# A change to a kernel

A Trainium2 kernel in Tile. Each change is traced through the code before it is run; then its result is given, and at the end why.

## The inputs

From the reference program:

~~~python
kernel_name = 'mk_adj_resnorm_d2_adj_1024_38a92d'
def setup_inputs(seed: int = 0):
    np.random.seed(seed)
    _w = jnp.asarray
    def _rec_inputs():
        import jax
        import jax.numpy as jnp
        _gk = jax.random.key(seed)
        x = -0.0003929 + 0.9999 * jax.random.normal(jax.random.fold_in(_gk, 1), (32, 512, 1024), jnp.float32)
        _w = (1.0 + jnp.arange(512, dtype=jnp.float32)) ** -0.5
        _w = _w / _w.mean()
        _pij = jnp.clip(0.0625 * _w[:, None] * _w[None, :], 0.0, 1.0)
        _a = jax.random.uniform(jax.random.fold_in(_gk, 2), (512, 512)) < _pij
        _a = jnp.logical_or(_a, jnp.swapaxes(_a, -1, -2))
        _a = jnp.logical_or(_a, jnp.eye(512, dtype=bool))
        _af = _a.astype(jnp.float32)
        _af = _af * jax.random.uniform(jax.random.fold_in(_gk, 3), (512, 512), jnp.float32, 0.05, 0.198159)
        adj = _af
        return x, adj
    x, adj = _rec_inputs()
    def _L0_gnn_setup():
        import jax, jax.numpy as jnp
        import numpy as np
        NEG_SLOPE = 0.01
        key = jax.random.key(seed)
        k1, k2, k3, k4, k5 = jax.random.split(key, 5)
        B, C, N, O = (32, 512, 1024, 512)
        x = jax.random.normal(k1, (B, C, N), dtype=jnp.float32)
        wq = jax.random.normal(k2, (C,), dtype=jnp.float32) * (1.0 / np.sqrt(C))
        wk = jax.random.normal(k3, (C,), dtype=jnp.float32) * (1.0 / np.sqrt(C))
        wm = jax.random.normal(k4, (O, C), dtype=jnp.float32) * (1.0 / np.sqrt(C))
        bm = jax.random.normal(k5, (O,), dtype=jnp.float32) * 0.01
        return {'x': x, 'wq': wq, 'wk': wk, 'wm': wm, 'bm': bm}
    _L0_gnn_all = _L0_gnn_setup()
    _L0_gnn_in = {k: v for k, v in _L0_gnn_all.items() if k in ('wq', 'wk', 'bm', )}
    del _L0_gnn_all
    def _L1_gnn_setup():
        import jax, jax.numpy as jnp
        import numpy as np
        DIM = 199
        K_HOP = 3
        def _khop_support(n, k):
            A = np.eye(n, dtype=np.float64)
            idx = np.arange(n)
            A[idx, (idx + 1) % n] = 1.0
            A[(idx + 1) % n, idx] = 1.0
            S = np.linalg.matrix_power(A, k)
            return (S > 0).astype(np.float32)
        key = jax.random.key(seed)
        kx, kk = jax.random.split(key)
        batch, n, f = (256, DIM, 1024)
        x = jax.random.normal(kx, (batch, n, f), dtype=jnp.float32)
        support = jnp.asarray(_khop_support(n, K_HOP))
        limit = float(np.sqrt(6.0 / (n + n)))
        kernel = jax.random.uniform(kk, (n, n), minval=-limit, maxval=limit, dtype=jnp.float32)
        bias = jnp.zeros((f,), dtype=jnp.float32)
        return {'x': x, 'support': support, 'kernel': kernel, 'bias': bias}
    _L1_gnn_all = _L1_gnn_setup()
    _L1_gnn_in = {k: v for k, v in _L1_gnn_all.items() if k in ('bias', )}
    del _L1_gnn_all
    return {
        "x": x,
        "adj": adj,
        "L0_gnn_wq": _L0_gnn_in["wq"],
        "L0_gnn_wk": _L0_gnn_in["wk"],
        "L0_gnn_bm": _L0_gnn_in["bm"],
        "L1_gnn_bias": _L1_gnn_in["bias"],
    }
~~~

## The kernel

This version passes the check below.

~~~python
from contextlib import ExitStack
import concourse.bass as bass
import concourse.tile as tile
from concourse import mybir
from concourse.masks import make_identity
from concourse._compat import with_exitstack
F32 = mybir.dt.float32
BF16 = mybir.dt.bfloat16
I8 = mybir.dt.int8
U32 = mybir.dt.uint32
AF = mybir.ActivationFunctionType
ALU = mybir.AluOpType
AX = mybir.AxisListType
NEG_SLOPE = 0.01
EPS = 1e-5
TINY = 2.0**-126
FAR = -1e30
@with_exitstack
def gat_gcn_resnorm_kernel(
    ctx: ExitStack,
    tc: tile.TileContext,
    x: bass.AP,
    adj: bass.AP,
    wq: bass.AP,
    wk: bass.AP,
    bm: bass.AP,
    bias: bass.AP,
    out: bass.AP,
):
    nc = tc.nc
    P = 128
    B, C, N = x.shape
    CT = C // P
    NT = N // P
    H = 512
    NH = N // H
    CE = C // 2 + 1
    ZW = C + 2
    G = P // 2
    RH = 60
    R = 2 * RH
    NB = N // R + 1
    LAST = N - (NB - 1) * R
    TL = 48
    NS = 2 * ((NB - 1) * RH + TL)
    const = ctx.enter_context(tc.tile_pool(name="const", bufs=1))
    xpool = ctx.enter_context(tc.tile_pool(name="xpool", bufs=12))
    tpool = ctx.enter_context(tc.tile_pool(name="tpool", bufs=2))
    gpool = ctx.enter_context(tc.tile_pool(name="gpool", bufs=1))
    ypool = ctx.enter_context(tc.tile_pool(name="ypool", bufs=4))
    vpool = ctx.enter_context(tc.tile_pool(name="vpool", bufs=4))
    junk = ctx.enter_context(tc.tile_pool(name="junk", bufs=1))
    small = ctx.enter_context(tc.tile_pool(name="small", bufs=3))
    ps_mm = ctx.enter_context(tc.tile_pool(name="ps_mm", bufs=3, space=bass.MemoryType.PSUM))
    ps_t = ctx.enter_context(tc.tile_pool(name="ps_t", bufs=1, space=bass.MemoryType.PSUM))
    dram = ctx.enter_context(tc.tile_pool(name="dram", bufs=1, space=bass.MemoryType.DRAM))
    ident = const.tile([P, P], F32, name="ident")
    make_identity(nc, ident)
    mhalf = const.tile([P, 1], F32, name="mhalf")
    nc.vector.memset(mhalf, -0.5)
    adj_sb = const.tile([P, CT, C], F32, name="adj_sb")
    nc.sync.dma_start(out=adj_sb, in_=adj.rearrange("(r p) c -> p r c", p=P))
    wq_sb = const.tile([P, CT], F32, name="wq_sb")
    nc.scalar.dma_start(out=wq_sb, in_=wq.rearrange("(t p) -> p t", p=P))
    wk_sb = const.tile([P, CT], F32, name="wk_sb")
    nc.scalar.dma_start(out=wk_sb, in_=wk.rearrange("(t p) -> p t", p=P))
    bm_sb = const.tile([P, CT], F32, name="bm_sb")
    nc.scalar.dma_start(out=bm_sb, in_=bm.rearrange("(t p) -> p t", p=P))
    bias_bc = const.tile([P, N], F32, name="bias_bc")
    nc.scalar.dma_start(out=bias_bc, in_=bias.partition_broadcast(P))
    tri = const.tile([P, 2, G], F32, name="tri")
    nc.vector.memset(tri, 1.0)
    for half in range(2):
        p0 = half * G
        nc.gpsimd.affine_select(
            out=tri[p0 : p0 + G, 0, :], in_=tri[p0 : p0 + G, 0, :], pattern=[[-2, G]],
            compare_op=ALU.is_ge, fill=0.0, base=half * RH, channel_multiplier=1,
        )
        nc.gpsimd.affine_select(
            out=tri[p0 : p0 + G, 1, :], in_=tri[p0 : p0 + G, 1, :], pattern=[[2, G]],
            compare_op=ALU.is_ge, fill=0.0, base=-2 - half * RH, channel_multiplier=-1,
        )
    nc.vector.memset(tri[:, :, 0:1], 1.0)
    for row, i in ((0, 0), (G, 1)):
        nc.vector.memset(tri[row : row + 1, i, :], 1.0)
        nc.vector.memset(tri[row : row + 1, 1 - i, :], 0.0)
    el = const.tile([P, 2], F32, name="el")
    nc.vector.memset(el[:, 0:1], 1.0)
    nc.vector.memset(el[:, 1:2], NEG_SLOPE)
    nc.vector.memset(el[0:1, :], 0.0)
    nc.vector.memset(el[G : G + 1, :], 0.0)
    nel = const.tile([P, 2], F32, name="nel")
    nc.vector.tensor_scalar(nel, el, -1.0, None, ALU.mult)
    first = const.tile([P, 2 * N - P], BF16, name="first")
    nc.vector.memset(first, TINY)
    nc.gpsimd.affine_select(
        out=first, in_=first, pattern=[[-1, 2 * N - P]], compare_op=ALU.is_ge,
        fill=0.0, base=N - P - 1, channel_multiplier=1,
    )
    zrow = const.tile([P, NT, ZW], F32, name="zrow")
    zs = const.tile([P, NB, ZW], F32, name="zs")
    nc.vector.memset(zs, 0.0)
    nc.vector.memset(zs[:, :, 0:1], FAR)
    nc.vector.memset(zs[:, :, C + 1 : ZW], 1.0)
    for row in (0, G):
        nc.vector.memset(zs[row : row + 1, :, C + 1 : ZW], 0.0)
    xs = {}
    def load(b, ct):
        xt = xpool.tile([P, N], F32, name=f"x_{b}_{ct}", tag="x")
        nc.sync.dma_start(out=xt, in_=x[b, ct * P : (ct + 1) * P, :])
        xs.setdefault(b, []).append(xt)
    for b in range(3):
        for ct in range(CT):
            load(b, ct)
    tdb = [dram.tile([3 * NS, ZW], F32, name=f"td{i}", tag=f"td{i}") for i in range(2)]
    for td in tdb:
        nc.sync.dma_start(
            out=td.rearrange("(s u) c -> s u c", u=3)[N:NS, 0, :], in_=zs[P + N - NS : P, 0, :]
        )
        odd = td.rearrange("(s w u) c -> s w (u c)", w=2, u=3)
        for r in range(0, NS // 2, P):
            n = min(P, NS // 2 - r)
            nc.sync.dma_start(
                out=odd[r : r + n, 1, ZW : 3 * ZW],
                in_=zs[0:n, 0:2, :].rearrange("p j c -> p (j c)"),
            )
    wmT = const.tile([P, CT, ZW], F32, name="wmT")
    for ct in range(CT):
        pt = ps_mm.tile([P, C], F32, name=f"pt_{ct}", tag="mm")
        for ot in range(CT):
            nc.tensor.transpose(
                pt[:, ot * P : (ot + 1) * P], adj_sb[:, ot, ct * P : (ct + 1) * P], ident
            )
        if ct % 2:
            nc.scalar.copy(wmT[:, ct, 1 : C + 1], pt)
        else:
            nc.vector.tensor_copy(wmT[:, ct, 1 : C + 1], pt)
    nc.vector.tensor_copy(wmT[:, :, 0], wq_sb)
    nc.vector.tensor_copy(wmT[:, :, C + 1], wk_sb)
    w1 = adj_sb
    nc.vector.tensor_tensor(w1, adj_sb, adj_sb, ALU.mult)
    for ct in range(CT):
        nc.vector.tensor_tensor(
            w1[:, ct, ct * P : (ct + 1) * P], w1[:, ct, ct * P : (ct + 1) * P], ident, ALU.add
        )
    info = {}
    ys = {}
    vs = {}
    ranks = {}
    due = {}
    gs = {}
    us = {}
    ops = {}
    zps = {}
    tabs = {}
    tds = {}
    mixes = {}
    bws = {}
    def project(b, nt, part):
        xb = xs[b]
        if part == 0:
            zps[b, nt] = ps_mm.tile([P, 2, H], F32, name=f"zp_{b}_{nt}", tag="mm")
        zp = zps[b, nt]
        for ct in range(part * CT // 2, (part + 1) * CT // 2):
            for h in range(2):
                nc.tensor.matmul(
                    zp[:, h, 0:CE],
                    xb[ct][:, nt * P : (nt + 1) * P],
                    wmT[:, ct, h * CE : (h + 1) * CE],
                    start=(ct == 0),
                    stop=(ct == CT - 1),
                )
        if part == 1:
            nc.scalar.copy(
                zrow[:, nt, :].rearrange("p (h c) -> p h c", h=2), zps.pop((b, nt))[:, :, 0:CE]
            )
    def spread(b):
        qb = ps_mm.tile([P, N], F32, name=f"qb_{b}", tag="mm")
        for nt in range(NT):
            nc.tensor.transpose(
                qb[:, nt * P : (nt + 1) * P], zrow[:, nt, 0:1].to_broadcast([P, P]), ident
            )
        qs = junk.tile([P, N], F32, name=f"qs_{b}", tag="qs")
        nc.scalar.copy(qs, qb)
        kc = small.tile([P, NT], F32, name=f"kc_{b}", tag="kc")
        nc.vector.tensor_copy(kc, zrow[:, :, C + 1])
        nc.vector.memset(zrow[:, :, C + 1], 1.0)
        td = tdb[b % 2]
        rank = small.tile([P, NT], F32, name=f"rank_{b}", tag="rank")
        ranki = small.tile([P, NT], U32, name=f"ranki_{b}", tag="ranki")
        sgn = small.tile([P, NT], F32, name=f"sgn_{b}", tag="sgn")
        qmax = small.tile([P, 1], F32, name=f"qmax_{b}", tag="qmax")
        bw = small.tile([P, 2], F32, name=f"bw_{b}", tag="bw")
        ranks[b] = (rank, ranki)
        tds[b] = td
        bws[b] = bw
        info[b] = (qs, kc, sgn, qmax)
    def place(b, nt):
        rank, ranki = ranks[b]
        qs = info[b][0]
        o = N - P - nt * P
        lt = junk.tile([P, N], I8, name=f"lt_{b}_{nt}", tag="lt")
        nc.vector.scalar_tensor_tensor(
            lt, qs, zrow[:, nt, 0:1], first[:, o : o + N],
            ALU.subtract, ALU.is_lt, accum_out=rank[:, nt : nt + 1],
        )
        nc.vector.tensor_scalar(ranki[:, nt : nt + 1], rank[:, nt : nt + 1], 3.0, None, ALU.mult)
    def send(b, nt):
        td, ranki = tds[b], ranks[b][1]
        sc = nc.gpsimd.indirect_dma_start(
            out=td[:, :],
            out_offset=bass.IndirectOffsetOnAxis(ap=ranki[:, nt : nt + 1], axis=0),
            in_=zrow[:, nt, :],
            in_offset=None,
            bounds_check=3 * N - 3,
            oob_is_err=False,
        )
        tc.declare_no_dep(sc.ins, group=f"sc_{b}", reason="ranks are distinct")
        tc.add_to_no_dep_group(f"sc_{b}", sc.ins)
    def order(b, nt):
        place(b, nt)
        send(b, nt)
    def top(b):
        qs, kc, sgn, qmax = info[b]
        nc.vector.tensor_reduce(qmax, qs, AX.X, ALU.max)
        nc.vector.tensor_scalar(bws[b], nel, qmax, None, ALU.mult)
    def count(b, nt):
        qs, kc, sgn, qmax = info[b]
        sg = junk.tile([P, N], I8, name=f"sg_{b}_{nt}", tag="sg")
        nc.scalar.activation(
            sg, qs, AF.Sign, bias=kc[:, nt : nt + 1], accum_out=sgn[:, nt : nt + 1]
        )
    def share(b):
        qs, kc, sgn, qmax = info[b]
        half = small.tile([P, NT], U32, name=f"half_{b}", tag="half")
        nc.vector.tensor_scalar(half, sgn, -0.25, 0.25 * N - 0.25, ALU.mult, ALU.add)
        idx = small.tile([P, NT], U32, name=f"idx_{b}", tag="idx")
        nc.vector.tensor_scalar(idx, half, 2.0, None, ALU.mult)
        t = small.tile([P, 2, NT], F32, name=f"tk_{b}", tag="tk")
        nc.vector.tensor_scalar(t[:, 0, :], kc, qmax, 0.0, ALU.add, ALU.min)
        nc.vector.tensor_scalar(t[:, 1, :], kc, qmax, 0.0, ALU.add, ALU.max)
        tl = small.tile([P, NT], F32, name=f"tl_{b}", tag="tl")
        nc.vector.scalar_tensor_tensor(tl, t[:, 0, :], NEG_SLOPE, t[:, 1, :], ALU.mult, ALU.add)
        ac = small.tile([P, NT, 3], F32, name=f"ac_{b}", tag="ac")
        nc.scalar.activation(ac[:, :, 1], t[:, 0, :], AF.Exp, scale=1.0 - NEG_SLOPE)
        nc.scalar.activation(ac[:, :, 2], t[:, 1, :], AF.Exp, scale=NEG_SLOPE - 1.0)
        info[b] = (idx, ac, kc, tl)
    def fetch(b):
        zd = tds[b].rearrange("(s u) c -> s u c", u=3)
        full = zd[0 : (NB - 1) * R, 0, :].rearrange("(j q p) c -> q p j c", q=2, p=RH)
        for half in range(2):
            r = (NB - 1) * R + half * RH
            n = min(RH, N - r)
            nc.sync.dma_start(
                out=zs[half * G + 1 : half * G + 1 + n, NB - 1, :], in_=zd[r : r + n, 0, :]
            )
        for j0, j1 in ((0, 2), (NB - 2, NB - 1), (2, NB - 2)):
            for half in range(2):
                nc.sync.dma_start(
                    out=zs[half * G + 1 : half * G + 1 + RH, j0:j1, :],
                    in_=full[half, :, j0:j1, :],
                )
    def weigh(b, part):
        bw = bws[b]
        if part == 0:
            w = small.tile([P, 2, NB], F32, name=f"w_{b}", tag="w")
            lt = junk.tile([P, 2, NB, G], F32, name=f"lw_{b}", tag="lw")
            tabs[b] = (lt, w)
        lt, w = tabs[b]
        some = ((NB - 2, NB), (0, 2)) if part == 0 else ((0, NB - 2), (2, NB))
        for i, (j0, j1) in enumerate(some):
            nc.scalar.activation(
                w[:, i, j0:j1], zs[:, j0:j1, 0], AF.Exp,
                bias=bw[:, i : i + 1], scale=el[:, i : i + 1],
            )
        for i, (j0, j1) in enumerate(some):
            nc.vector.tensor_tensor(
                lt[:, i, j0:j1],
                tri[:, i, :].unsqueeze(1).to_broadcast([P, j1 - j0, G]),
                w[:, i, j0:j1].unsqueeze(2).to_broadcast([P, j1 - j0, G]),
                ALU.mult,
            )
    def table(b, step):
        lt, td = tabs[b][0], tds[b].rearrange("(s w u) c -> s w u c", w=2, u=3)
        tp = ps_t.tile([P, 2, H], F32, name=f"tp_{b}_{step}", tag="t")
        js = (NB - 1 - step, step)
        for h in range(2):
            for i, j in enumerate(js):
                nc.tensor.matmul(
                    tp[i * G : (i + 1) * G, h, 0:CE], lt[:, i, j, :],
                    zs[:, j, h * CE : (h + 1) * CE], start=True, stop=True,
                )
        ts = tpool.tile([P, ZW], F32, name=f"ts_{b}_{step}", tag="ts")
        nc.scalar.copy(ts.rearrange("p (h c) -> p h c", h=2), tp[:, :, 0:CE])
        for i, j in enumerate(js):
            to = j - 1 + 2 * i
            if 0 <= to < NB and i == 0:
                nc.gpsimd.tensor_copy(zs[0:1, to, 1:ZW], ts[0:1, 1:ZW])
            elif 0 <= to < NB:
                nc.scalar.copy(zs[G : G + 1, to, 1:ZW], ts[G : G + 1, 1:ZW])
        for i, j in enumerate(js):
            n = RH if j < NB - 1 else TL
            nc.sync.dma_start(
                out=td[j * RH : j * RH + n, 0, 1 + i, :], in_=ts[i * G + 1 : i * G + 1 + n, :]
            )
    def pick(b, mt):
        idx = info[b][0]
        if mt == 0:
            gs[b] = gpool.tile([P, NT, 3 * ZW], F32, name=f"g_{b}", tag="g")
        nc.gpsimd.indirect_dma_start(
            out=gs[b][:, mt, :],
            out_offset=None,
            in_=tds[b].rearrange("(s u) c -> s (u c)", u=3),
            in_offset=bass.IndirectOffsetOnAxis(ap=idx[:, mt : mt + 1], axis=0),
            bounds_check=N,
            oob_is_err=False,
        )
    def shares(b, k0=0, k1=NT):
        idx, ac, kc, tl = info[b]
        if k0 == 0:
            g = gs.pop(b).rearrange("p k (u c) -> p k u c", u=3)
            ra = small.tile([P, NT, 3], F32, name=f"ra_{b}", tag="ra")
            mixes[b] = (g, ra)
        g, ra = mixes[b]
        n, ks = k1 - k0, slice(k0, k1)
        t = small.tile([P, NT], F32, name=f"s_{b}_{k0}", tag="s")[:, 0:n]
        den = small.tile([P, NT], F32, name=f"den_{b}_{k0}", tag="den")[:, 0:n]
        nc.vector.tensor_tensor(t, g[:, ks, 0, 0], kc[:, ks], ALU.add)
        nc.vector.scalar_tensor_tensor(t, t, NEG_SLOPE, t, ALU.mult, ALU.max)
        nc.vector.tensor_tensor(t, t, tl[:, ks], ALU.subtract)
        nc.scalar.activation(ac[:, ks, 0], t, AF.Exp)
        nc.vector.tensor_tensor(ra[:, ks], g[:, ks, :, C + 1], ac[:, ks], ALU.mult)
        nc.vector.tensor_reduce(den, ra[:, ks], AX.X, ALU.add)
        nc.vector.reciprocal(den, den)
        nc.vector.tensor_tensor(
            ra[:, ks], ac[:, ks], den.unsqueeze(2).to_broadcast([P, n, 3]), ALU.mult
        )
    def scale(b, some):
        g, ra = mixes[b]
        for k in some:
            u = g[:, k, 1, 1 : C + 1]
            nc.scalar.activation(u, u, AF.Copy, scale=ra[:, k, 1:2])
    def gain(b, some):
        g, ra = mixes[b]
        for k in some:
            u = g[:, k, 1, 1 : C + 1]
            for i in (2, 0):
                nc.vector.scalar_tensor_tensor(
                    u, g[:, k, i, 1 : C + 1], ra[:, k, i : i + 1], u, ALU.mult, ALU.add
                )
            us.setdefault(b, []).append(u)
    def stats(key, t):
        who = "_".join(str(i) for i in key)
        st = small.tile([P, NH, 6], F32, name=f"st_{who}", tag="st")
        for h in range(NH):
            nc.vector.bn_stats(st[:, h, :], t[:, h * H : (h + 1) * H])
        mv = small.tile([P, 2], F32, name=f"mv_{who}", tag="mv")
        nc.vector.bn_aggr(mv, st)
        due[key] = [t, mv]
    def root(*key):
        mv = due[key][1]
        rs = small.tile([P, 1], F32, name="rs_" + "_".join(str(i) for i in key), tag="rs")
        nc.gpsimd.tensor_scalar(rs, mv[:, 1:2], EPS, None, ALU.add)
        nc.gpsimd.tensor_tensor(rs, rs, mhalf, ALU.pow)
        due[key].append(rs)
    def shift(*key):
        t, mv, rs = due[key]
        nb = small.tile([P, 1], F32, name="nb_" + "_".join(str(i) for i in key), tag="nb")
        nc.vector.scalar_tensor_tensor(nb, mv[:, 0:1], -1.0, rs, ALU.mult, ALU.mult)
        due[key].append(nb)
    def apply(*key):
        t, mv, rs, nb = due.pop(key)
        nc.scalar.activation(t, t, AF.Identity, bias=nb, scale=rs)
    def turn(b, ot):
        ub = us[b]
        op = ps_mm.tile([P, N], F32, name=f"op_{b}_{ot}", tag="mm")
        for mt in range(NT):
            nc.tensor.transpose(
                op[:, mt * P : (mt + 1) * P], ub[mt][:, ot * P : (ot + 1) * P], ident
            )
        t = ypool.tile([P, N], F32, name=f"y_{b}_{ot}", tag="y")
        nc.scalar.activation(t, op, AF.Relu, bias=bm_sb[:, ot : ot + 1])
        ys.setdefault(b, []).append(t)
    def join(b, ot):
        if ot > 0:
            shift(0, b, ot - 1)
        t = ys[b][ot]
        nc.vector.tensor_tensor(t, t, xs[b][ot], ALU.add)
        stats((0, b, ot), t)
        if ot > 0:
            apply(0, b, ot - 1)
    def layer1(b, mt, h, cts=range(CT)):
        yt = ys[b]
        if (b, mt) not in ops:
            ops[b, mt] = ps_mm.tile([P, N], F32, name=f"o1_{b}_{mt}", tag="mm")
        for ct in cts:
            nc.tensor.matmul(
                ops[b, mt][:, h * H : (h + 1) * H],
                w1[:, ct, mt * P : (mt + 1) * P],
                yt[ct][:, h * H : (h + 1) * H],
                start=(ct == 0),
                stop=(ct == CT - 1),
            )
    def layer1g(b, mts, ct):
        for mt in mts:
            for h in range(NH):
                layer1(b, mt, h, (ct,))
    def stats1(b, mt):
        t = vpool.tile([P, N], F32, name=f"v_{b}_{mt}", tag="v")
        nc.vector.tensor_tensor(t, ops.pop((b, mt)), bias_bc, ALU.add)
        stats((1, b, mt), t)
        vs[b, mt] = t
    def store(b, mt):
        nc.sync.dma_start(out=out[b, mt * P : (mt + 1) * P, :], in_=vs.pop((b, mt)))
    def last(b, mt):
        op = ops.pop((b, mt))
        t = vpool.tile([P, N], F32, name=f"v_{b}_{mt}", tag="v")
        st = small.tile([P, NH, 6], F32, name=f"st_1_{b}_{mt}", tag="st")
        mv = small.tile([P, 2], F32, name=f"mv_1_{b}_{mt}", tag="mv")
        halves = [slice(h * H, (h + 1) * H) for h in range(NH)]
        for h, some in enumerate(halves):
            nc.vector.tensor_tensor(t[:, some], op[:, some], bias_bc[:, some], ALU.add)
            nc.vector.bn_stats(st[:, h, :], t[:, some])
            if h == 0:
                shift(1, b, mt - 1)
                apply(1, b, mt - 1)
                store(b, mt - 1)
        nc.vector.bn_aggr(mv, st)
        due[1, b, mt] = [t, mv]
        root(1, b, mt)
        shift(1, b, mt)
        t, mv, rs, nb = due.pop((1, b, mt))
        nc.scalar.activation(t[:, halves[0]], t[:, halves[0]], AF.Identity, bias=nb, scale=rs)
        nc.vector.tensor_scalar(
            t[:, halves[1]], t[:, halves[1]], rs, nb, ALU.mult, ALU.add
        )
        for some in halves:
            nc.sync.dma_start(out=out[b, mt * P : (mt + 1) * P, some], in_=t[:, some])
    def begin():
        for z in range(NT):
            project(0, z, 0)
            project(0, z, 1)
        spread(0)
        for nt in range(NT):
            order(0, nt)
        top(0)
        fetch(0)
        for z in range(NT):
            project(1, z, 0)
            project(1, z, 1)
            count(0, z)
        share(0)
        weigh(0, 0)
        weigh(0, 1)
        spread(1)
        for z in range(NT):
            project(2, z, 0)
            if 2 * z < NB:
                table(0, 2 * z)
            if z < NT // 2:
                order(1, 2 * z)
            project(2, z, 1)
            if 2 * z + 1 < NB:
                table(0, 2 * z + 1)
            if z < NT // 2:
                order(1, 2 * z + 1)
            if z == NT // 2:
                for mt in range(NT):
                    pick(0, mt)
                top(1)
                fetch(1)
            if z >= NT // 2:
                for nt in range(3 * z - 12, min(3 * z - 9, NT)):
                    count(1, nt)
        spread(2)
        share(1)
    def opening():
        place(2, 0)
        weigh(1, 0)
        place(2, 1)
        place(2, 2)
        table(1, 0)
        table(1, 1)
        weigh(1, 1)
        shares(0, 0, NT // 2)
        for k in range(NT // 2):
            scale(0, [k])
            gain(0, [k])
            if k % 2:
                table(1, 2 + k // 2)
        shares(0, NT // 2, NT)
        for k in range(NT // 2, NT):
            scale(0, [k])
            gain(0, [k])
            if k % 2:
                table(1, 2 + k // 2)
        for nt in range(3):
            send(2, nt)
        for ot in range(CT):
            turn(0, ot)
            if ot < NB - 6:
                table(1, 6 + ot)
            join(0, ot)
            root(0, 0, ot)
            load(3, ot)
        shift(0, 0, CT - 1)
        apply(0, 0, CT - 1)
        for mt in range(NT):
            pick(1, mt)
        for nt in range(3, NT):
            place(2, nt)
            send(2, nt)
        for nt in range(NT):
            count(2, nt)
        top(2)
        fetch(2)
        for ct in range(CT):
            layer1g(0, range(CT - 1), ct)
        for mt in range(CT - 1):
            stats1(0, mt)
            root(1, 0, mt)
        for ct in range(CT):
            layer1g(0, (CT - 1,), ct)
        shares(1, 0, NT // 2)
        scale(1, range(NT // 2))
        gain(1, range(NT // 2))
    def slot(s):
        new, mid, old = s + 2, s + 1, s - 1
        tz, oz = NT // 2, NT // 2 - 1
        for z in range(NT):
            step, ot = 2 * (z - tz), z - oz
            project(new, z, 0)
            if z == 0:
                for mt in range(CT - 1):
                    shift(1, old, mt)
                stats1(old, CT - 1)
            if step >= 0:
                table(mid, step)
            if ot == 0:
                turn(s, ot)
            if 0 < ot <= CT:
                root(0, s, ot - 1)
            project(new, z, 1)
            if z == 0:
                root(1, old, CT - 1)
                shares(s, NT // 2, NT)
                apply(1, old, 0)
            if z == 1:
                scale(s, (4, 5))
                gain(s, (4, 5))
                shift(1, old, CT - 1)
                apply(1, old, 1)
            if z == 2:
                weigh(mid, 0)
                weigh(mid, 1)
                scale(s, (6, 7))
                gain(s, (6, 7))
                apply(1, old, 2)
            if 0 < ot < CT:
                turn(s, ot)
            if step >= 0:
                table(mid, step + 1)
            if 0 <= ot < CT:
                join(s, ot)
            if z == 3:
                share(mid)
                apply(1, old, CT - 1)
            if ot == CT:
                shift(0, s, CT - 1)
                apply(0, s, CT - 1)
            if z < CT:
                store(old, z)
            if new + 1 < B and 0 < ot <= CT:
                load(new + 1, ot - 1)
        spread(new)
        layer1(s, 0, 0, range(0, CT // 2))
        table(mid, NB - 1)
        layer1(s, 0, 0, range(CT // 2, CT))
        for h in range(CT * NH):
            if h > 0:
                layer1(s, h // NH, h % NH)
            if h < 3:
                for nt in range(3 * h, min(3 * h + 3, NT)):
                    place(new, nt)
                    count(new, nt)
                    if h == 0:
                        send(new, nt)
            if h == 2:
                for mt in range(NT):
                    pick(mid, mt)
                for nt in range(3, NT):
                    send(new, nt)
                stats1(s, 0)
                root(1, s, 0)
                top(new)
                fetch(new)
            if h == 4:
                stats1(s, 1)
                root(1, s, 1)
            if h == 6:
                stats1(s, 2)
                root(1, s, 2)
                shares(mid, 0, NT // 2)
                scale(mid, range(NT // 2))
                gain(mid, range(NT // 2))
    def end():
        s, mid, old = B - 2, B - 1, B - 3
        for mt in range(CT - 1):
            shift(1, old, mt)
        stats1(old, CT - 1)
        root(1, old, CT - 1)
        shares(s, NT // 2, NT)
        for k in range(NT // 2, NT):
            scale(s, [k])
            gain(s, [k])
            if k % 2:
                apply(1, old, k // 2 - 2)
        weigh(mid, 0)
        shift(1, old, CT - 1)
        weigh(mid, 1)
        share(mid)
        for ot in range(CT):
            turn(s, ot)
            if ot > 0:
                table(mid, ot - 1)
            join(s, ot)
            root(0, s, ot)
            if ot < 2:
                apply(1, old, 2 + ot)
        for mt in range(CT):
            store(old, mt)
        shift(0, s, CT - 1)
        apply(0, s, CT - 1)
        step = CT - 1
        for ct in range(CT):
            for mt in range(CT - 1):
                layer1g(s, (mt,), ct)
                if mt < 2 and step < NB:
                    table(mid, step)
                    step += 1
        for mt in range(NT):
            pick(mid, mt)
        for mt in range(CT - 1):
            stats1(s, mt)
            root(1, s, mt)
        for ct in range(CT):
            layer1g(s, (CT - 1,), ct)
        for mt in range(CT - 1):
            shift(1, s, mt)
        stats1(s, CT - 1)
        root(1, s, CT - 1)
        for k0 in range(0, NT, 2):
            shares(mid, k0, k0 + 2)
            scale(mid, range(k0, k0 + 2))
            gain(mid, range(k0, k0 + 2))
            if k0 < 6:
                apply(1, s, k0 // 2)
        for ot in range(CT):
            turn(mid, ot)
            join(mid, ot)
            root(0, mid, ot)
        shift(0, mid, CT - 1)
        apply(0, mid, CT - 1)
        shift(1, s, CT - 1)
        apply(1, s, CT - 1)
        for mt in range(CT):
            store(s, mt)
        for ct in range(CT):
            layer1g(mid, range(CT - 1), ct)
        for ct in range(CT):
            layer1g(mid, (CT - 1,), ct)
        for mt in range(CT - 1):
            stats1(mid, mt)
            root(1, mid, mt)
            if mt > 0:
                shift(1, mid, mt - 1)
                apply(1, mid, mt - 1)
                store(mid, mt - 1)
        last(mid, CT - 1)
    with tc.manual_schedule():
        begin()
        opening()
        for s in range(1, B - 2):
            slot(s)
        end()
_INS = ["x", "adj", "L0_gnn_wq", "L0_gnn_wk", "L0_gnn_bm", "L1_gnn_bias"]
_OUTS = [((32, 512, 1024), "float32")]
def kernel(**inputs):
    import numpy as _np
    import concourse.bacc as _bacc
    import concourse.tile as _tile
    from concourse import mybir as _mybir
    from concourse.bass_utils import run_bass_kernel_spmd as _run
    nc = _bacc.Bacc("TRN2", target_bir_lowering=False, num_devices=1)
    arrays, args = {}, []
    for name in _INS:
        a = _np.ascontiguousarray(inputs[name])
        arrays[f"in_{name}_dram"] = a
        args.append(nc.dram_tensor(f"in_{name}_dram", a.shape, _mybir.dt.from_np(a.dtype), kind="ExternalInput").ap())
    for i, (shape, dtype) in enumerate(_OUTS):
        dt = _mybir.dt.from_np(_np.dtype(dtype))
        args.append(nc.dram_tensor(f"out_{i}_dram", shape, dt, kind="ExternalOutput").ap())
    with _tile.TileContext(nc) as tc:
        gat_gcn_resnorm_kernel(tc, *args)
    r = _run(nc, [arrays], core_ids=[0])
    got = tuple(r.results[0][f"out_{i}_dram"] for i in range(len(_OUTS)))
    return got[0]
~~~

## The check

Each version is built for the chip and then run in the instruction-level simulator with its race detector on. The run must end, and the outputs must be finite and agree with the reference within bounds. A version can fail by a data race, a semaphore race, a deadlock, NaN or inf, wrong values, a read of memory that it has not written, or a refusal by the build. The simulator fills memory that was never written with NaN and refuses most reads of bytes that still belong to an earlier tile. Tile gives a tile its slot at its first write; tiles of one tag take their slots in the order in which the code first writes them, while other ready work may be reordered; a deadlock over slots is found when the kernel is built.

## Change 1, to the kernel above

~~~diff
--- before.py
+++ after.py
@@ -174,14 +174,14 @@
             nc.scalar.copy(
                 zrow[:, nt, :].rearrange("p (h c) -> p h c", h=2), zps.pop((b, nt))[:, :, 0:CE]
             )
-    def spread(b):
+    def spread(b, copy=nc.scalar.copy):
         qb = ps_mm.tile([P, N], F32, name=f"qb_{b}", tag="mm")
         for nt in range(NT):
             nc.tensor.transpose(
                 qb[:, nt * P : (nt + 1) * P], zrow[:, nt, 0:1].to_broadcast([P, P]), ident
             )
         qs = junk.tile([P, N], F32, name=f"qs_{b}", tag="qs")
-        nc.scalar.copy(qs, qb)
+        copy(qs, qb)
         kc = small.tile([P, NT], F32, name=f"kc_{b}", tag="kc")
         nc.vector.tensor_copy(kc, zrow[:, :, C + 1])
         nc.vector.memset(zrow[:, :, C + 1], 1.0)
@@ -315,7 +315,7 @@
             bounds_check=N,
             oob_is_err=False,
         )
-    def shares(b, k0=0, k1=NT):
+    def own(b, k0=0, k1=NT):
         idx, ac, kc, tl = info[b]
         if k0 == 0:
             g = gs.pop(b).rearrange("p k (u c) -> p k u c", u=3)
@@ -324,17 +324,24 @@
         g, ra = mixes[b]
         n, ks = k1 - k0, slice(k0, k1)
         t = small.tile([P, NT], F32, name=f"s_{b}_{k0}", tag="s")[:, 0:n]
-        den = small.tile([P, NT], F32, name=f"den_{b}_{k0}", tag="den")[:, 0:n]
         nc.vector.tensor_tensor(t, g[:, ks, 0, 0], kc[:, ks], ALU.add)
         nc.vector.scalar_tensor_tensor(t, t, NEG_SLOPE, t, ALU.mult, ALU.max)
         nc.vector.tensor_tensor(t, t, tl[:, ks], ALU.subtract)
         nc.scalar.activation(ac[:, ks, 0], t, AF.Exp)
+    def norm(b, k0=0, k1=NT):
+        idx, ac, kc, tl = info[b]
+        g, ra = mixes[b]
+        n, ks = k1 - k0, slice(k0, k1)
+        den = small.tile([P, NT], F32, name=f"den_{b}_{k0}", tag="den")[:, 0:n]
         nc.vector.tensor_tensor(ra[:, ks], g[:, ks, :, C + 1], ac[:, ks], ALU.mult)
         nc.vector.tensor_reduce(den, ra[:, ks], AX.X, ALU.add)
         nc.vector.reciprocal(den, den)
         nc.vector.tensor_tensor(
             ra[:, ks], ac[:, ks], den.unsqueeze(2).to_broadcast([P, n, 3]), ALU.mult
         )
+    def shares(b, k0=0, k1=NT):
+        own(b, k0, k1)
+        norm(b, k0, k1)
     def scale(b, some):
         g, ra = mixes[b]
         for k in some:
@@ -368,9 +375,12 @@
         nb = small.tile([P, 1], F32, name="nb_" + "_".join(str(i) for i in key), tag="nb")
         nc.vector.scalar_tensor_tensor(nb, mv[:, 0:1], -1.0, rs, ALU.mult, ALU.mult)
         due[key].append(nb)
-    def apply(*key):
+    def apply(*key, by=None):
         t, mv, rs, nb = due.pop(key)
-        nc.scalar.activation(t, t, AF.Identity, bias=nb, scale=rs)
+        if by is None:
+            nc.scalar.activation(t, t, AF.Identity, bias=nb, scale=rs)
+        else:
+            by.tensor_scalar(t, t, rs, nb, ALU.mult, ALU.add)
     def turn(b, ot):
         ub = us[b]
         op = ps_mm.tile([P, N], F32, name=f"op_{b}_{ot}", tag="mm")
@@ -446,43 +456,50 @@
         top(0)
         fetch(0)
         for z in range(NT):
+            if z == NT - 2:
+                weigh(0, 0)
+            if z == NT - 1:
+                weigh(0, 1)
             project(1, z, 0)
+            if z == NT - 1:
+                table(0, 0)
             project(1, z, 1)
             count(0, z)
+        table(0, 1)
         share(0)
-        weigh(0, 0)
-        weigh(0, 1)
         spread(1)
         for z in range(NT):
+            step = 2 * z + 2
+            for nt in range(2 * z, 2 * z + 2):
+                if nt < NT:
+                    place(1, nt)
             project(2, z, 0)
-            if 2 * z < NB:
-                table(0, 2 * z)
+            if step < NB:
+                table(0, step)
             if z < NT // 2:
-                order(1, 2 * z)
+                send(1, 2 * z)
             project(2, z, 1)
-            if 2 * z + 1 < NB:
-                table(0, 2 * z + 1)
+            if step + 1 < NB:
+                table(0, step + 1)
             if z < NT // 2:
-                order(1, 2 * z + 1)
-            if z == NT // 2:
+                send(1, 2 * z + 1)
+            if z == NT // 2 - 1:
+                top(1)
+                fetch(1)
                 for mt in range(NT):
                     pick(0, mt)
-                top(1)
-                fetch(1)
-            if z >= NT // 2:
-                for nt in range(3 * z - 12, min(3 * z - 9, NT)):
+            if z >= NT // 2 - 1:
+                for nt in range(2 * z - 6, min(2 * z - 4, NT)):
                     count(1, nt)
+            if z == NT - 2:
+                weigh(1, 0)
+        weigh(1, 1)
+        table(1, 0)
+        share(1)
         spread(2)
-        share(1)
     def opening():
-        place(2, 0)
-        weigh(1, 0)
-        place(2, 1)
-        place(2, 2)
-        table(1, 0)
+        shares(0, 0, NT // 2)
         table(1, 1)
-        weigh(1, 1)
-        shares(0, 0, NT // 2)
         for k in range(NT // 2):
             scale(0, [k])
             gain(0, [k])
@@ -494,8 +511,6 @@
             gain(0, [k])
             if k % 2:
                 table(1, 2 + k // 2)
-        for nt in range(3):
-            send(2, nt)
         for ot in range(CT):
             turn(0, ot)
             if ot < NB - 6:
@@ -507,10 +522,8 @@
         apply(0, 0, CT - 1)
         for mt in range(NT):
             pick(1, mt)
-        for nt in range(3, NT):
-            place(2, nt)
-            send(2, nt)
         for nt in range(NT):
+            order(2, nt)
             count(2, nt)
         top(2)
         fetch(2)
@@ -536,8 +549,6 @@
                 stats1(old, CT - 1)
             if step >= 0:
                 table(mid, step)
-            if ot == 0:
-                turn(s, ot)
             if 0 < ot <= CT:
                 root(0, s, ot - 1)
             project(new, z, 1)
@@ -551,17 +562,18 @@
                 shift(1, old, CT - 1)
                 apply(1, old, 1)
             if z == 2:
-                weigh(mid, 0)
-                weigh(mid, 1)
                 scale(s, (6, 7))
                 gain(s, (6, 7))
+                weigh(mid, 0)
                 apply(1, old, 2)
-            if 0 < ot < CT:
+            if 0 <= ot < CT:
                 turn(s, ot)
             if step >= 0:
                 table(mid, step + 1)
             if 0 <= ot < CT:
                 join(s, ot)
+            if step == 0:
+                weigh(mid, 1)
             if z == 3:
                 share(mid)
                 apply(1, old, CT - 1)
@@ -572,7 +584,7 @@
                 store(old, z)
             if new + 1 < B and 0 < ot <= CT:
                 load(new + 1, ot - 1)
-        spread(new)
+        spread(new, nc.vector.tensor_copy)
         layer1(s, 0, 0, range(0, CT // 2))
         table(mid, NB - 1)
         layer1(s, 0, 0, range(CT // 2, CT))
@@ -605,37 +617,36 @@
                 gain(mid, range(NT // 2))
     def end():
         s, mid, old = B - 2, B - 1, B - 3
+        shares(s, NT // 2, NT)
+        scale(s, range(NT // 2, NT))
+        gain(s, range(NT // 2, NT))
+        weigh(mid, 0)
         for mt in range(CT - 1):
             shift(1, old, mt)
+        for ot in range(CT):
+            turn(s, ot)
+            if ot > 1:
+                table(mid, ot - 2)
+            if ot == 2:
+                weigh(mid, 1)
+            join(s, ot)
+            root(0, s, ot)
+        share(mid)
+        shift(0, s, CT - 1)
+        apply(0, s, CT - 1)
         stats1(old, CT - 1)
         root(1, old, CT - 1)
-        shares(s, NT // 2, NT)
-        for k in range(NT // 2, NT):
-            scale(s, [k])
-            gain(s, [k])
-            if k % 2:
-                apply(1, old, k // 2 - 2)
-        weigh(mid, 0)
+        for mt in range(CT - 1):
+            apply(1, old, mt, by=nc.vector)
         shift(1, old, CT - 1)
-        weigh(mid, 1)
-        share(mid)
-        for ot in range(CT):
-            turn(s, ot)
-            if ot > 0:
-                table(mid, ot - 1)
-            join(s, ot)
-            root(0, s, ot)
-            if ot < 2:
-                apply(1, old, 2 + ot)
+        apply(1, old, CT - 1, by=nc.vector)
         for mt in range(CT):
             store(old, mt)
-        shift(0, s, CT - 1)
-        apply(0, s, CT - 1)
-        step = CT - 1
+        step = 2
         for ct in range(CT):
             for mt in range(CT - 1):
                 layer1g(s, (mt,), ct)
-                if mt < 2 and step < NB:
+                if step < NB:
                     table(mid, step)
                     step += 1
         for mt in range(NT):
@@ -647,14 +658,19 @@
             layer1g(s, (CT - 1,), ct)
         for mt in range(CT - 1):
             shift(1, s, mt)
-        stats1(s, CT - 1)
-        root(1, s, CT - 1)
-        for k0 in range(0, NT, 2):
-            shares(mid, k0, k0 + 2)
+            apply(1, s, mt)
+        own(mid, 0, 2)
+        norm(mid, 0, 2)
+        scale(mid, range(0, 2))
+        for k0 in range(2, NT, 2):
+            own(mid, k0, k0 + 2)
+            if k0 == 2:
+                stats1(s, CT - 1)
+                root(1, s, CT - 1)
+            gain(mid, range(k0 - 2, k0))
+            norm(mid, k0, k0 + 2)
             scale(mid, range(k0, k0 + 2))
-            gain(mid, range(k0, k0 + 2))
-            if k0 < 6:
-                apply(1, s, k0 // 2)
+        gain(mid, range(NT - 2, NT))
         for ot in range(CT):
             turn(mid, ot)
             join(mid, ot)
@@ -667,8 +683,8 @@
             store(s, mt)
         for ct in range(CT):
             layer1g(mid, range(CT - 1), ct)
-        for ct in range(CT):
-            layer1g(mid, (CT - 1,), ct)
+        for h in range(NH):
+            layer1(mid, CT - 1, h)
         for mt in range(CT - 1):
             stats1(mid, mt)
             root(1, mid, mt)
~~~

### Trace

1. The hunks, in the diff's order.
- `spread` takes a `copy` argument; it touches `qs` (junk, 1 buffer) and PSUM `qb`.
- `shares` is split into `own` and `norm`; tags `s`, `den`, `ra`.
- `apply` gains `by=`, a `tensor_scalar` over `t` with `rs` and `nb`.
- `begin`: `weigh`, `table`, `place`, `send`, `pick`, `fetch` and `count` move; `zs`, `tdb`, `zrow`, tag `lw`.
- `opening`: the early `place(2, ..)` calls go; `weigh(1, ..)` and `table(1, 0)` move to `begin`.
- `slot`: `turn(s, 0)` comes after the second half of `project`; `weigh(mid, 1)` comes after steps 0 and 1; `spread` copies on VectorE.
- `end`: the `apply(1, old, ..)` calls move behind the turn/join loop; `table` steps shift; the tail is interleaved with `own`/`norm`; the last `layer1` is ordered by half. Tags `rs`, `nb`, `mv`, `y`, `v`, PSUM `mm`.

2. `spread(new, nc.vector.tensor_copy)` calls `copy(qs, qb)`, so out and in keep their positions. VectorE may read PSUM, as the Trainium skill's PSUM page states, and the destination is fp32 SBUF. The comparison in `place` needs exact values, and an fp32 copy keeps them. Closed.

3. `own` and `norm` define the names they use: `mixes[b]` is set by `own` at `k0 == 0`, and `norm` reads it afterwards. In the tail, `own(mid, 0, 2)` is first. `scale(mid, range(0, 2))` follows `norm(mid, 0, 2)`, and `gain` of those two follows `scale`. The last `gain(mid, range(NT - 2, NT))` covers 6 and 7. All eight `us` entries are appended in order. Closed.

4. `begin`: NB = 1024 // 120 + 1 = 9. Are all tables of batch 0 written before `pick(0, ..)`? `table(0, 0)` and `table(0, 1)` are issued before the loop. Then z=0 gives steps 2 and 3, z=1 gives 4 and 5, z=2 gives 6 and 7, and z=3 gives 8 (9 fails `step + 1 < NB`). The picks are at z=3, after step 8, and `fetch(1)` overwrites `zs` after step 8 as well. Closed.

5. `zrow`: is a row block sent before it is overwritten? At z=0, `send(1, 0)` precedes `project(2, 0, 1)`, which writes block 0; `send(1, 1)` then reads block 1, not yet overwritten. At z=1, block 1 is written after that send. At z=3, blocks 6 and 7 are sent while block 3 is written. `place(1, 2z)` and `place(1, 2z+1)` precede both sends. Closed.

6. `count(1, nt)`: z=3 gives 0,1; z=4 gives 2,3; z=5 gives 4,5; z=6 gives 6,7; z=7 gives an empty range. `share(1)` follows with `sgn` complete, and `spread(2)` reuses the one `qs` slot only after those counts. Closed. `lw_1` is first written at z=6, after `table(0, 8)` at z=3, so its one slot is free.

7. `opening`: steps 1, then 2,3 (k=1,3), 4,5 (k=5,7), and 6,7,8 (ot=0..2), all before `pick(1, ..)`. Closed.

8. `slot`: `weigh(mid, 1)` at z=4 comes after steps 0 and 1. Part 0 covers i=0 for j 7..8 and i=1 for j 0..1. Step 0 uses j=8 and 0, and step 1 uses j=7 and 1. Step 2 is at z=5. The carries write `zs[.., to, 1:ZW]` while `weigh` reads column 0 only. `turn(s, 0)` at z=3 follows `gain(s, (6, 7))` at z=2. Closed.

9. In `end`, `weigh(mid, 1)` is at ot=2 after `table(mid, 0)`, and `table(mid, 1)` at ot=3 uses part 0. `step = 2` then runs to 8 in the 12 trips. Closed.

10. `end`, the statistics tiles. Does each new tile of a tag find one of 3 slots (`small`, `bufs=3`)? Slots run for s = 1..29, so at entry s=30, mid=31, old=29. `slot(29)` issued `root(1, 29, 0)`, `root(1, 29, 1)` and `root(1, 29, 2)` at h=2, 4, 6. Its `apply(1, ..)` calls were for old=28. The three `rs` slots therefore hold `rs_1_29_0`, `rs_1_29_1` and `rs_1_29_2`, and each is still to be read by `apply(1, 29, ..)`.

11. The new order on VectorE is: `shift(1, 29, 0..2)`, which writes three `nb` tiles; then the ot loop with `join(30, ot)`; only after the loop, `for mt in range(CT - 1): apply(1, old, mt, by=nc.vector)`.
- ot=0: `join(30, 0)` makes `mv_0_30_0`. The `mv` slot is free, since `shift(1, 29, 0)` was the last reader of `mv_1_29_0`. `root(0, 30, 0)` on GpSimd first writes `rs_0_30_0`, the fourth tile of tag `rs`. It must wait for the release of `rs_1_29_0`, whose last reader is `apply(1, 29, 0, by=nc.vector)`.
- ot=1: `join(30, 1)` begins with `shift(0, 30, 0)` on VectorE, which reads `rs_0_30_0` and writes `nb_0_30_0`. It waits for `root(0, 30, 0)`.
- `apply(1, 29, 0)` stands behind that shift in VectorE's stream. VectorE is a strict FIFO queue by the Trainium skill's TensorE page.
The cycle is: shift(0,30,0) → root(0,30,0) → apply(1,29,0) → shift(0,30,0).

12. Could reordering break it? The body runs in `tc.manual_schedule()`, which names the written order as the schedule. A second cycle closes on one engine: before the loop the three `nb` slots hold `nb_1_29_0..2`, and `shift(0, 30, 0)` needs a fourth while all three readers are later VectorE instructions.

13. Does the count contradict earlier code? In `slot`, `root(1, old, CT - 1)` is also a fourth `rs`. There the release is `apply(1, old, 0)` on ScalarE, and nothing ahead of it on ScalarE or in its inputs needs `rs_1_old_3`. `shift(1, old, CT - 1)`, at z=1, follows `apply(1, old, 0)` in the code, so the fourth `nb` has its slot too. In the former `end`, applies 0 and 1 were issued on ScalarE inside the k loop, before `shift(1, old, CT - 1)`, and applies 2 and 3 at ot=0 and 1. Only the new `end` puts all releases behind their dependants.

14. Remaining places: the new `tensor_scalar` form has [P,1] fp32 pointers `rs` and `nb` of one dtype, as in `last`, and is legal. `for h in range(NH): layer1(mid, CT - 1, h)` runs each half's chain from ct=0 to 3, with start and stop in place.

15. Weighing: data order, indices and operands hold in steps 2 to 9. The slot cycle over `rs` and `nb` follows from 3 slots, 3 live tiles and releases placed later in VectorE's stream, so it does not depend on timing. It is expected to be met when the slots are laid out at build time, before any value is computed. Forecast: a deadlock in `end`.

Verdict before the run: it deadlocks (chance of passing: 4 in 100).

### Result

The version deadlocked.

~~~text
DeadlockException: Deadlock detected!
Tile rs_0_30_0_17354 (needed by I-17355, InstTensorScalarPtr from kernel.py::370) is waiting for a slot of tag 'rs' of pool 'small' (bufs=3); all of that tag's slots are held by rs_1_29_0_17225, rs_1_29_1_17254, rs_1_29_2_17273.
If the tiles on a line above must be live at the same time, raise bufs= for their tag or give some of them another tag.
  line 719, in kernel: with _tile.TileContext(nc) as tc:
~~~

## Trying a fix

Step 11 already found this fault, with the slot count of step 10: rs_0_30_0 finds all 3 slots of tag 'rs' held by rs_1_29_0, rs_1_29_1 and rs_1_29_2. The repair has to place their readers, the three old applies, before the turn/join loop, which also frees the nb slots of step 12.

~~~diff
--- before.py
+++ after.py
@@ -624,4 +624,5 @@
         for mt in range(CT - 1):
             shift(1, old, mt)
+            apply(1, old, mt, by=nc.vector)
         for ot in range(CT):
             turn(s, ot)
@@ -637,6 +638,4 @@
         stats1(old, CT - 1)
         root(1, old, CT - 1)
-        for mt in range(CT - 1):
-            apply(1, old, mt, by=nc.vector)
         shift(1, old, CT - 1)
         apply(1, old, CT - 1, by=nc.vector)
~~~

Each old apply now follows its shift on VectorE, so the rs and nb tiles of batch 29 have their last readers ahead of join(30, 0). In the loop every root finds the preceding apply already written, and the later fourth root of batch 29 does too. The tail holds at most rs_1_30_3 and one or two tiles of batch 31. No buffer is added. The remaining risk is a second fault in the rearranged begin, slot or tail that the build has not yet exposed. Chance of passing: 88 in 100.

The patched version passed the check.

The run confirms that the build orders every instruction and that the outputs agree; the patched version was not run on a chip. The patch cures the fault and keeps `by=nc.vector`, but gives up placing these three applies behind the joins. "The repair has to place their readers, the three old applies, before the turn/join loop" asks too much: by the code, `apply(1, old, 0)` there frees the one `rs` and one `nb` slot needed. The bound given for the tail holds only from `own(mid, 0, 2)` on: just before it, `rs_1_30_0..2` take all three slots, and their applies are written before the next root.

## Why change 1 failed

The deciding rule is that `small` has `bufs=3` and a slot is freed only after its tile's last use, so where `tc.manual_schedule()` fixes an engine's order, the reader that frees a slot may not stand behind an instruction that needs the tile waiting for it, unless another slot of the tag can come free. The count comes from the code. Before the change, applies 0 and 1 were issued on ScalarE in the k loop, ahead of the turns and joins, and 2 and 3 at ot=0 and 1.

On a chip. The build stops while the instructions are being ordered, so no program exists and nothing reaches a chip.

The trace in hindsight. Steps 10 and 11 decided it, and they hold. Step 12 rests on a guess in reading `tc.manual_schedule()` as fixing the order; the message fits that reading without proving it. The `nb` cycle of step 12 was not reported. By the code it is real in the failing version, and the patched version lacks it, because the three applies that read `nb_1_29_0..2` now precede the loop. The pass fits the closed doubts on table order, `zrow` reuse and `own`/`norm`.

To carry over. When the readers of small rotating tiles are moved behind a loop that allocates the same tag, or onto another engine, count the live tiles against `bufs`. Then check that neither the inputs of the releasing reader nor an instruction ahead of it on its engine depends on the tile that waits for its slot.
